# A change to a kernel

A Trainium2 kernel in raw Bass. Each change is traced through the code before it is run; then its result is given, and at the end why.

## The inputs

The reference program's inputs, by name, type and shape:

~~~text
x: float32 [2, 256, 256]
fside_BxSxS_0: float32 [2, 256, 256]
ctx_1024: float32 [2, 4096, 256]
L0_xattn_Wq: float32 [256, 256]
L0_xattn_bq: float32 [256]
L0_xattn_Wk: float32 [256, 256]
L0_xattn_bk: float32 [256]
L0_xattn_Wv: float32 [256, 256]
L0_xattn_bv: float32 [256]
L0_xattn_Wp: float32 [256, 256]
L0_xattn_bp: float32 [256]
L0_attn_q_w: float32 [256, 256]
L0_attn_q_b: float32 [256]
L0_attn_k_w: float32 [256, 256]
L0_attn_k_b: float32 [256]
L0_attn_v_w: float32 [256, 256]
L0_attn_v_b: float32 [256]
L0_attn_o_w: float32 [256, 256]
L0_attn_o_b: float32 [256]
L0_ffn_w1s: float32 [256, 1024]
L0_ffn_w2s: float32 [256, 1024]
L0_ffn_w3s: float32 [1024, 256]
L0_ffn_W1: float32 [8, 256, 1024]
L0_ffn_W2: float32 [8, 256, 1024]
L0_ffn_W3: float32 [8, 1024, 256]
L0_ffn_Wg: float32 [256, 8]
L1_xattn_w_q: float32 [256, 256]
L1_xattn_b_q: float32 [256]
L1_xattn_w_k: float32 [256, 256]
L1_xattn_b_k: float32 [256]
L1_xattn_w_v: float32 [256, 256]
L1_xattn_b_v: float32 [256]
L1_xattn_w_o: float32 [256, 256]
L1_xattn_b_o: float32 [256]
L1_attn_Wqkv: float32 [768, 256]
L1_attn_bqkv: float32 [768]
L1_attn_Wout: float32 [256, 256]
L1_attn_bout: float32 [256]
L1_attn_Wimp: float32 [1, 256]
L1_attn_bimp: float32 [1]
L1_attn_Walpha: float32 [16, 256]
L1_attn_balpha: float32 [16]
L1_attn_spike_threshold: float32 []
L1_attn_log_k: float32 [16]
L1_attn_qk_scale: float32 []
L1_ffn_W_r: float32 [256, 256]
L1_ffn_W_k: float32 [256, 256]
L1_ffn_W_v: float32 [256, 256]
L1_ffn_mu_r: float32 [256]
L1_ffn_mu_k: float32 [256]
L2_xattn_Wq: float32 [256, 256]
L2_xattn_bq: float32 [256]
L2_xattn_Aq: float32 [16, 256]
L2_xattn_Bq: float32 [256, 16]
L2_xattn_Wf: float32 [512, 256]
L2_xattn_bf: float32 [512]
L2_xattn_Af: float32 [16, 256]
L2_xattn_Bf: float32 [512, 16]
L2_xattn_Wp: float32 [256, 256]
L2_xattn_bp: float32 [256]
L2_xattn_Ap: float32 [16, 256]
L2_xattn_Bp: float32 [256, 16]
L2_attn_W_in: float32 [256, 1024]
L2_attn_conv_w: float32 [512, 1, 4]
L2_attn_conv_b: float32 [512]
L2_attn_W_x: float32 [512, 33]
L2_attn_W_dt: float32 [512, 1]
L2_attn_b_dt: float32 [512]
L2_attn_A_log: float32 [16]
L2_attn_D: float32 [512]
L2_attn_W_out: float32 [512, 256]
L2_ffn_Wg: float32 [256, 8]
L2_ffn_W1: float32 [8, 256, 1024]
L2_ffn_b1: float32 [8, 1024]
L2_ffn_W2: float32 [8, 1024, 256]
L2_ffn_b2: float32 [8, 256]
L3_xattn_q_w: float32 [256, 256]
L3_xattn_k_w: float32 [256, 256]
L3_xattn_norm_w: float32 [256]
L3_xattn_gate_w: float32 [256, 256]
L3_xattn_gate_b: float32 [256]
L3_attn_Wq: float32 [256, 512]
L3_attn_Wk: float32 [256, 512]
L3_attn_Wv: float32 [256, 512]
L3_attn_Wo: float32 [512, 256]
L3_ffn_Wq: float32 [256, 256]
L3_ffn_Wk_c: float32 [256, 64]
L3_ffn_Wv_c: float32 [256, 64]
L3_ffn_Wk: float32 [64, 256]
L3_ffn_Wv: float32 [64, 256]
L3_ffn_Wo: float32 [256, 256]
L3_ffn_W_shared_in: float32 [256, 1024]
L3_ffn_W_shared_out: float32 [512, 256]
L3_ffn_W1_shared: float32 [256, 1024]
L3_ffn_W2_experts: float32 [8, 512, 256]
L3_ffn_Wg_gate: float32 [256, 2]
L3_ffn_We_gate: float32 [256, 8]
L3_ffn_group_bias: float32 [2]
L3_ffn_expert_bias: float32 [8]
L3_ffn_norm1_w: float32 [256]
L3_ffn_norm2_w: float32 [256]
~~~

## The kernel

This version passes the check below. Parts that the changes do not touch are left out, as marked.

~~~python
from contextlib import ExitStack, contextmanager
import concourse.bass as bass
import numpy as np
from concourse import mybir
F32 = mybir.dt.float32
ACT = mybir.ActivationFunctionType
ALU = mybir.AluOpType
AX = mybir.AxisListType
P = 128
B = 2
T = 256
C = 256
H = 16
KC = C // P
NT = B * T // P
NTOK = B * T
TB = T // P
S = 4096
ST = S // P
E = 8
FF = 1024
FC = FF // P
MASKED = -1.0e30
# ... lines 24 to 32 left out
    def __init__(self, engine, done):
        self.engine, self.done, self.n = engine, done, 0
# ... lines 35 to 38 left out
class Pool:
    def __init__(self, nc, es, prefix):
        self.nc, self.es, self.prefix = nc, es, prefix
    def sb(self, name, shape, dt=F32):
        return self.es.enter_context(self.nc.sbuf_tensor(f"{self.prefix}_{name}", shape, dt))
    def ps(self, name, shape, dt=F32):
        return self.es.enter_context(self.nc.psum_tensor(f"{self.prefix}_{name}", shape, dt))
@contextmanager
def pool(nc, prefix):
    with ExitStack() as es:
        yield Pool(nc, es, prefix)
def load(nc, pairs):
    with stage(nc, "loaded_sp", "loaded_act") as (block, loaded_sp, loaded_act):
        @block.sync
        def _(sp):
            for dst, src in pairs[0::2]:
                sp.dma_start(dst, src).then_inc(loaded_sp, 16)
            sp.wait_ge(loaded_sp, 16 * len(pairs[0::2]))
        @block.scalar
        def _(act):
            for dst, src in pairs[1::2]:
                act.dma_start(dst, src).then_inc(loaded_act, 16)
            if pairs[1::2]:
                act.wait_ge(loaded_act, 16 * len(pairs[1::2]))
def normalize(nc, K, X, xn, xnT, eps, rms=False, w=None):
# ... lines 64 to 69 left out
        shift = p.sb("shift", [P, NT])
# ... lines 71 to 104 left out
            def _(act):
                act.wait_ge(var_ready, 1)
                nc.scalar.activation(sd[:], var[:], ACT.Sqrt).then_inc(sd_ready, 1)
# ... lines 108 to 114 left out
                        last = nc.tensor.transpose(psT[:, k, t * P:(t + 1) * P], xn[:, t, k * P:(k + 1) * P], K["ident"])
                last.then_inc(turned, 1)
def gemms(nc, K, jobs, ring=4):
    with pool(nc, f"gem{nc.next_id()}") as p:
        banks = p.ps("banks", [P, ring, 512])
        turn = [sum(1 for j in jobs[:n] if j[4] == jobs[n][4]) for n in range(len(jobs))]
# ... lines 121 to 123 left out
            def view(n):
                return banks[0:jobs[n][0], n % ring, 0:jobs[n][1]]
# ... lines 126 to 133 left out
                            last = nc.tensor.transpose(view(n)[:, at:at + rows.shape[0]], rows, K["ident"])
# ... lines 135 to 154 left out
def vcopy(nc, dst):
    return lambda ps, step: nc.vector.tensor_copy(dst, ps)
def scopy(nc, dst):
    return lambda ps, step: nc.scalar.copy(dst, ps)
def vadd(nc, dst, other):
    return lambda ps, step: nc.vector.tensor_tensor(dst, ps, other, ALU.add)
def vbias(nc, dst, bias):
    return lambda ps, step: nc.vector.tensor_scalar(dst, ps, bias, None, ALU.add)
def sbias(nc, dst, bias):
    return lambda ps, step: nc.scalar.activation(dst, ps, ACT.Identity, bias=bias)
def project_T(W, n_out, xT, evac, engine, cols=NTOK, kc=KC):
    return [(P, cols, [(W[:, k, m * P:(m + 1) * P], xT[:, k, 0:cols]) for k in range(kc)], evac(m), engine)
            for m in range(n_out // P)]
def project_rows(W, n_out, xT, evac, engine, bias=None, tiles=NT, kc=KC, ones=None):
    extra = [(ones, bias)] if bias is not None else []
    return [(P, n_out, [(xT[:, k, t * P:(t + 1) * P], W[:, k, 0:n_out]) for k in range(kc)] + extra, evac(t), engine)
            for t in range(tiles)]
def over_heads(x, nh):
    return x.unsqueeze(1).to_broadcast([P, nh, x.shape[1]])
def attention(nc, K, groups, nh, scale, key_tiles, mask):
    HP = P // nh
    D = HP // 2
    G = len(groups)
    PAIRS = nh // 2
    CB = key_tiles // 2
    UNITS = CB * PAIRS
    SLOTS = 3
    NP = 3
    with pool(nc, f"att{nc.next_id()}") as p:
        psS = p.ps("psS", [P, SLOTS, 2, 512])
        psO = p.ps("psO", [P, 512])
        psM = p.ps("psM", [P, 512])
        parts = p.sb("parts", [P, nh, 2 * CB])
        mpads = [p.sb(f"mpad{i}", [P, TB, P]) for i in range(2)]
        qB = p.sb("qB", [P, 2, T])
        probs = p.sb("probs", [P, NP, 2, 512])
        OT = p.sb("OT", [P, T])
        rec = p.sb("rec", [P, T])
        if mask:
            mska = p.sb("mska", [P, 2, 512])
            mskb = p.sb("mskb", [P, 2, 2, 512])
        with stage(nc, "dve_step", "scores_ready", "max_taken", "masked", "max_ready", "max_turned",
# ... lines 197 to 207 left out
                def free_slot(n):
                    if n >= SLOTS:
                        kind, g, u = order[n - SLOTS]
                        pe.wait_ge(probs_ready if kind else max_taken, g * UNITS + u + 1)
# ... lines 212 to 230 left out
                        last = nc.tensor.transpose(psM[:, t * P:(t + 1) * P], mpads[g % 2][:, t, :], K["ident"])
# ... lines 232 to 275 left out
            def _(dve):
# ... lines 277 to 287 left out
                            step(nc.vector.tensor_tensor(mska[:], src, over_heads(K["mask_q"].rearrange("p s n -> p (s n)"), 2), ALU.add))
# ... lines 289 to 302 left out
                def shift(g):
                    dve.wait_ge(max_turned, g + 1)
                    nc.vector.tensor_tensor(qB[:, g % 2, :], psM[:, 0:T], groups[g][0], ALU.add).then_inc(shifted, 1)
                def add_mask(g):
                    for u in range(UNITS):
                        n, w = place[1, g, u], g * UNITS + u
                        dve.wait_ge(scores_ready, n + 1)
                        if w >= 2:
                            dve.wait_ge(probs_ready, w - 1)
                        nc.vector.tensor_tensor(mskb[:, w % 2, :, :], psS[:, n % SLOTS, :, :],
                                                over_heads(K["mask_k"].rearrange("p s n -> p (s n)"), 2), ALU.add).then_inc(masked, 1)
                def copy_o(g):
                    dve.wait_ge(probs_used, (g + 1) * UNITS)
                    if g:
                        dve.wait_ge(out_ready, g)
                    nc.vector.tensor_copy(OT[:], psO[:, 0:T]).then_inc(o_copied, 1)
                def divide(g):
                    dve.wait_ge(sums_ready, g + 1)
                    if g:
                        dve.wait_ge(out_ready, g)
                    nc.vector.reciprocal(rec[:], psM[:, 0:T]).then_inc(sums_used, 1)
                    dve.wait_ge(sums_used, g + 1)
                    nc.vector.tensor_tensor(groups[g][3], OT[:], rec[:], ALU.mult).then_inc(out_ready, 1)
# ... lines 326 to 337 left out
            def _(act):
                for g in range(G):
                    for u in range(UNITS):
                        n, w = place[1, g, u], g * UNITS + u
                        if w >= NP:
                            act.wait_ge(probs_used, w - NP + 1)
                        if mask:
                            act.wait_ge(masked, w + 1)
                            src = mskb[:, w % 2, :, :]
                        else:
# ... lines 348 to 353 stand in the diff
        n = sum(int(np.prod(shape[1:])) for _, shape in self.specs.values())
        self.tile = p.sb("weights", [P, n])
        cut = [n * i // 4 for i in range(5)]
        load(nc, [(self.tile[:, a:b], arrays[name][:, a:b]) for a, b in zip(cut, cut[1:]) if b > a])
    def __getitem__(self, key):
        at, shape = self.specs[key]
        n = int(np.prod(shape[1:]))
        view = self.tile[0:shape[0], at:at + n]
        if len(shape) == 3:
            view = view.rearrange("p (k n) -> p k n", k=shape[1])
        return view
def add_to_residual(nc, K, X, W, attT, kc, bias):
    gemms(nc, K, project_rows(W, C, attT, lambda t: vadd(nc, X[:, t, :], X[:, t, :]), "v",
                           bias=bias, kc=kc, ones=K["ones"][0:1, :]))
def alibi_attention(nc, K, X, arrays, specs):
    with pool(nc, "l0a") as p:
        w = Weights(nc, p, "L0_attn", arrays, specs)
        xn = p.sb("xn", [P, NT, C])
        xnT = p.sb("xnT", [P, KC, NTOK])
        qT = p.sb("qT", [P, 4, NTOK])
        kT = p.sb("kT", [P, 4, NTOK])
        v = p.sb("v", [P, NT, 512])
        attT = p.sb("attT", [P, 4, NTOK])
# ... lines 377 to 385 left out
def self_attend(nc, K, qT, kT, v, attT, nh, mask, k_tokens=T):
    chunks = H // nh
    groups = []
    for b in range(B):
        for c in range(chunks):
            def values(kt, b=b, c=c):
                return v[:, b * TB + kt, c * P:(c + 1) * P]
            groups.append((qT[:, c, b * T:(b + 1) * T], kT[:, c, b * T:(b + 1) * T], values, attT[:, c, b * T:(b + 1) * T]))
    attention(nc, K, groups, nh, float(C // H) ** -0.5, TB, mask)
def turn_all(K, rows, tiles, width, evac, engine):
    return [(P, P * min(4, tiles), [("turn", rows[:, t0 + t, k * P:(k + 1) * P], t * P) for t in range(min(4, tiles))],
# ... lines 397 to 490 stand in the diff
        w = Weights(nc, p, "L2_xattn", arrays, specs)
        xn = p.sb("xn", [P, NT, C])
        xnT = p.sb("xnT", [P, KC, NTOK])
        side = p.sb("side", [P, NT, C])
        sideT = p.sb("sideT", [P, KC, NTOK])
        qT = p.sb("qT", [P, 4, NTOK])
        kT = p.sb("kT", [P, 4, NTOK])
        v = p.sb("v", [P, NT, 512])
        attT = p.sb("attT", [P, 4, NTOK])
# ... lines 500 to 509 left out
        jobs = []
        for W, Bm, lo, xT, dst, bias in ((w["q"], w["Bq"], lowq, xnT, qT, w["bq"]), (w["k"], w["Bk"], lowf, sideT, kT, w["bk"])):
# ... lines 512 to 525 left out
def complex_attention(nc, K, X, arrays, specs):
    with pool(nc, "l3a") as p:
        w = Weights(nc, p, "L3_attn", arrays, specs)
        xn = p.sb("xn", [P, NT, C])
        xnT = p.sb("xnT", [P, KC, NTOK])
        qT = p.sb("qT", [P, 8, NTOK])
        kT = p.sb("kT", [P, 8, NTOK])
        v = p.sb("v", [P, NT, 1024])
        attT = p.sb("attT", [P, 8, NTOK])
# ... lines 535 to 546 left out
        xnT = p.sb("xnT", [P, KC, NTOK])
# ... lines 548 to 587 left out
        xnT = p.sb("xnT", [P, KC, NTOK])
# ... lines 589 to 593 left out
        at = p.sb("at", [P, NT, E])
        first = p.sb("first", [P, NT])
# ... lines 596 to 701 left out
            xnT = p1.sb("xnT", [P, KC, NTOK])
# ... lines 703 to 792 left out
            R = p1.sb("R", [P, H, 512])
# ... lines 794 to 838 left out
                        step(nc.vector.tensor_tensor(A[:, h, :], A[:, h, :], K["mask_q"].rearrange("p s n -> p (s n)"), ALU.add))
# ... lines 840 to 860 left out
                    def _(act):
                        for i in range(4):
                            act.wait_ge(shifted, i + 1)
                            nc.scalar.activation(A[:, 4 * i:4 * i + 4, :], A[:, 4 * i:4 * i + 4, :], ACT.Exp).then_inc(exp_ready, 1)
# ... lines 865 to 882 left out
        xnT = p.sb("xnT", [P, KC, NTOK])
# ... lines 884 to 895 left out
        cx = p.sb("cx", [P, ST, C])
        cxT = p.sb("cxT", [P, KC, S])
# ... lines 898 to 926 left out
                    def _(act):
                        act.wait_ge(top_ready, 2)
                        nc.scalar.activation(sc[:], sc[:], ACT.Exp, bias=top[:, 0:1], scale=1.0 / 16.0, accum_out=tot[:]).then_inc(exp_ready, 1)
                        act.wait_ge(exp_ready, 1)
# ... lines 931 to 943 left out
def state_space(nc, K, X, arrays, specs):
    DI = 2 * C
    CH = DI // P
    NS = 16
# ... lines 948 to 950 left out
        xnT = p.sb("xnT", [P, KC, NTOK])
# ... lines 952 to 956 left out
        raw = p.sb("raw", [P, CH, NTOK])
# ... lines 958 to 987 left out
            def _(act):
                step = Steps(act, act_step)
                step(nc.scalar.activation(delta[:], raw[:], ACT.Abs))
                step(nc.scalar.activation(delta[:], delta[:], ACT.Exp, scale=-1.0))
                nc.scalar.activation(delta[:], delta[:], ACT.Ln, bias=K["ones"][:, 0:1]).then_inc(soft_ready, 1)
# ... lines 993 to 1017 left out
                            last = nc.tensor.matmul(ps[:, s % 2, :], K["ident"][0:n, r:r + 1].to_broadcast([n, P]), xp[:, :], start=True, stop=True)
# ... lines 1019 to 1026 left out
                            nc.tensor.matmul(psY[:, m, :], K["ident"], hc[:, i % 3, :], start=s == 0, stop=s == NS - 1).then_inc(summed, 1)
                @block.scalar
                def _(act):
                    for i in range(NS * CH):
                        if i >= 3:
                            act.wait_ge(states_ready, 2 * (i - 2))
                        nc.scalar.activation(decay[:, i % 3, :], delta[:, i % CH, :], ACT.Exp, scale=A[:, i // CH:i // CH + 1]).then_inc(decay_ready, 1)
# ... lines 1034 to 1061 left out
                        step(nc.vector.scalar_tensor_tensor(out=yT[:, m, :], in0=xs[:, m, :], scalar=w["D"][:, m:m + 1], in1=psY[:, m, :],
                                                            op0=ALU.mult, op1=ALU.add))
# ... lines 1064 to 1069 left out
        xnT = p.sb("xnT", [P, KC, NTOK])
        W1 = [p.sb(f"W1_{i}", [P, KC, FF]) for i in range(2)]
        W2 = [p.sb(f"W2_{i}", [P, FC, C]) for i in range(2)]
        score = p.sb("score", [P, E, NT])
# ... lines 1074 to 1076 left out
        scores = p.sb("scores", [P, E, NTOK])
# ... lines 1078 to 1096 left out
                    nc.vector.scalar_tensor_tensor(out=junk[:, 1, :], in0=scores[:, e, :], scalar=score[:, e, t:t + 1], in1=w["before"][:, t, :],
                                                   op0=ALU.is_equal, op1=ALU.mult, accum_out=same[:, e, t:t + 1]).then_inc(counted, 1)
# ... lines 1099 to 1104 left out
        place = p.sb("place", [P, NT, P])
# ... lines 1106 to 1108 left out
        rows = p.sb("rows", [P, C])
# ... lines 1110 to 1140 left out
                                last = nc.tensor.transpose(psP[:, t, :], place[:, t, :], K["ident"])
# ... lines 1142 to 1155 left out
                            nc.tensor.matmul(psR[:, :], K["ones"][0:1, :], b2[0:1, i * C:(i + 1) * C], start=False, stop=True).then_inc(rows_ready, 1)
# ... lines 1157 to 1214 left out
            xnT = p1.sb("xnT", [P, KC, NTOK])
            lowk = p1.sb("lowk", [64, 1, NTOK])
            lowv = p1.sb("lowv", [64, 1, NTOK])
            qT = p1.sb("qT", [P, 4, NTOK])
            kT = p1.sb("kT", [P, 4, NTOK])
            v = p1.sb("v", [P, NT, 512])
            attT = p1.sb("attT", [P, 4, NTOK])
# ... lines 1222 to 1268 left out
            def _(dve):
                nc.vector.tensor_tensor(X[:], X[:], s1[:], ALU.add).then_inc(added, 1)
                dve.wait_ge(added, 1)
def group_weights(nc, p, logit, gate):
    G, EG = 2, E // 2
    names = ("gmax", "gsum", "gp", "emax", "esum", "ep", "prob", "rank", "cmp")
    shapes = ((P, NT), (P, NT), (P, NT, G), (P, NT, G), (P, NT, G), (P, NT, E), (P, NT, E), (P, NT, E), (P, NT, E))
    gmax, gsum, gp, emax, esum, ep, prob, rank, cmp = (p.sb(n, list(s)) for n, s in zip(names, shapes))
    with stage(nc, "dve_step", "shifted", "exp_ready") as (block, dve_step, shifted, exp_ready):
        @block.scalar
        def _(act):
            act.wait_ge(shifted, 2)
            nc.scalar.activation(gp[:], gp[:], ACT.Exp).then_inc(exp_ready, 1)
            nc.scalar.activation(ep[:], ep[:], ACT.Exp).then_inc(exp_ready, 1)
        @block.vector
        def _(dve):
# ... lines 1285 to 1296 left out
            V.tensor_tensor(by_group(ep), by_group(ep), each(flat(emax), EG), ALU.subtract).then_inc(shifted, 1)
# ... lines 1298 to 1332 left out
    ("L3_ffn", rope_and_groups),
]
def build(nc, x, out, arrays, specs, layers=None):
    with pool(nc, "top") as p:
        X = p.sb("X", [P, NT, C])
# ... lines 1338 to 1343 stand in the diff
                layer(nc, K, X, arrays, specs)
        with stage(nc, "stored") as (block, stored):
            @block.sync
            def _(sp):
                for t in range(NT):
                    sp.dma_start(out[t // TB, (t % TB) * P:(t % TB + 1) * P, :], X[:, t, :]).then_inc(stored, 16)
                sp.wait_ge(stored, 16 * NT)
def chunks(w):
    k, n = w.shape
    if k <= P:
        return w.reshape(k, 1, n)
    return w.reshape(k // P, P, n).transpose(1, 0, 2)
def pad_heads(w, d=16, fill=0.0):
    lead = w.shape[:-1]
    out = np.zeros(lead + (w.shape[-1] // d, 2 * d), np.float32)
    out[..., :d] = w.reshape(lead + (-1, d))
    out[..., d] = fill
    return out.reshape(lead + (-1,))
def column(v):
    return v.reshape(-1, P).T
def row(v):
    return v.reshape(1, -1)
# ... lines 1366 to 1377 left out
def constants():
    i = np.arange(P)
    q, k = np.arange(T)[:, None], np.arange(T)[None, :]
    mask_q = np.where(k <= q, 0.0, MASKED).astype(np.float32)
    return {
        "ident": np.eye(P, dtype=np.float32),
# ... lines 1384 to 1389 stand in the diff
def alibi_tables():
    slopes = np.array([2.0 ** (-8.0 / H) * (2.0 ** (-8.0 / H)) ** i for i in range(H)], np.float32)
    pos = np.tile(np.arange(T, dtype=np.float32), B)
    q = np.zeros((H, 32, NTOK), np.float32)
    k = np.zeros((H, 32, NTOK), np.float32)
# ... lines 1395 to 1399 left out
def layouts(i):
# ... lines 1401 to 1403 left out
    return {
        "consts": constants(),
        "L0_attn": {
            "q": chunks(pad_heads(i["L0_attn_q_w"].T)), "k": chunks(pad_heads(i["L0_attn_k_w"].T)),
            "v": chunks(pad_heads(i["L0_attn_v_w"].T)), "o": chunks(pad_heads(i["L0_attn_o_w"]).T),
            "bq": column(pad_heads(i["L0_attn_q_b"])), "bk": column(pad_heads(i["L0_attn_k_b"], fill=1.0)),
            "bv": row(pad_heads(i["L0_attn_v_b"], fill=1.0)), "bo": row(i["L0_attn_o_b"]),
# ... lines 1411 to 1426 stand in the diff
        },
        "L1_attn": {
            "qk": chunks(i["L1_attn_Wqkv"][:2 * C].T), "v": chunks(i["L1_attn_Wqkv"][2 * C:].T), "o": chunks(i["L1_attn_Wout"].T),
            "gates": chunks(np.concatenate([i["L1_attn_Walpha"], i["L1_attn_Wimp"]]).T),
# ... lines 1431 to 1484 left out
    at, spec = 0, {}
# ... lines 1486 to 1492 left out
    arrays, specs = {}, {}
    for name, blocks in layouts(inputs).items():
        if layers is not None and name not in layers and name != "consts":
            continue
        arrays[name], specs[name] = pack(blocks)
# ... lines 1498 to 1514 left out
    arrays, specs = lay_out({k: _np.asarray(v) for k, v in inputs.items()})
# ... lines 1516 to 1520 left out
~~~

## The check

Each version is built for the chip and then run in the instruction-level simulator with its race detector on. The run must end, and the outputs must be finite and agree with the reference within bounds. A version can fail by a data race, a semaphore race, a deadlock, NaN or inf, wrong values, a read of memory that it has not written, or a refusal by the build. The simulator fills memory that was never written with NaN and refuses most reads of bytes that still belong to an earlier tile.

## Change 1, to the kernel above

~~~diff
--- before.py
+++ after.py
@@ -348,6 +348,326 @@
                             act.wait_ge(scores_ready, n + 1)
                             src = psS[:, n % SLOTS, :, :]
                         nc.scalar.activation(probs[:, w % NP, :, :], src, ACT.Exp, scale=scale).then_inc(probs_ready, 1)
+BF16 = mybir.dt.bfloat16
+Q_PARTS = (0, 0, 0, 1, 1, 2)
+K_PARTS = (0, 1, 2, 0, 1, 0)
+D = C // H
+STACK = 6 * D
+SHIFT = STACK
+PLAIN_ROWS = STACK + 3
+def store_parts(nc, K, jobs):
+    with pool(nc, f"prt{nc.next_id()}") as p:
+        RING = 4
+        banks = p.ps("banks", [P, RING, 512])
+        left = p.sb("left", [P, RING, 512])
+        parts = p.sb("parts", [P, RING, 3, 512], BF16)
+        with stage(nc, "product_ready", "first_ready", "rest_ready", "second_ready", "third_ready", "stored") as \
+                (block, product_ready, first_ready, rest_ready, second_ready, third_ready, stored):
+            @block.tensor
+            def _(pe):
+                for n, (m, w, terms, _, _) in enumerate(jobs):
+                    if n >= RING:
+                        pe.wait_ge(rest_ready, n - RING + 1)
+                    for i, term in enumerate(terms):
+                        if term[0] == "turn":
+                            _, rows, at = term
+                            last = nc.tensor.transpose(banks[0:m, n % RING, at:at + rows.shape[0]], rows, K["ident"])
+                        else:
+                            last = nc.tensor.matmul(banks[0:m, n % RING, 0:w], *term, start=i == 0, stop=i == len(terms) - 1)
+                    last.then_inc(product_ready, 1)
+            @block.scalar
+            def _(act):
+                for n, (m, w, _, bias, _) in enumerate(jobs):
+                    act.wait_ge(product_ready, n + 1)
+                    if n >= RING:
+                        act.wait_ge(stored, 16 * (n - RING + 1))
+                    dst, src = parts[0:m, n % RING, 0, 0:w], banks[0:m, n % RING, 0:w]
+                    if bias is None:
+                        nc.scalar.copy(dst, src).then_inc(first_ready, 1)
+                    else:
+                        nc.scalar.activation(dst, src, ACT.Identity, bias=bias).then_inc(first_ready, 1)
+            @block.vector
+            def _(dve):
+                def third(n):
+                    m, w = jobs[n][0:2]
+                    dve.wait_ge(second_ready, n + 1)
+                    nc.vector.tensor_tensor(parts[0:m, n % RING, 2, 0:w], left[0:m, n % RING, 0:w], parts[0:m, n % RING, 1, 0:w],
+                                            ALU.subtract).then_inc(third_ready, 1)
+                for n, (m, w, _, bias, _) in enumerate(jobs):
+                    dve.wait_ge(first_ready, n + 1)
+                    if n >= RING:
+                        dve.wait_ge(third_ready, n - RING + 1)
+                    dst, src, first = left[0:m, n % RING, 0:w], banks[0:m, n % RING, 0:w], parts[0:m, n % RING, 0, 0:w]
+                    if bias is None:
+                        nc.vector.tensor_tensor(dst, src, first, ALU.subtract).then_inc(rest_ready, 1)
+                    else:
+                        nc.vector.scalar_tensor_tensor(out=dst, in0=src, scalar=bias, in1=first, op0=ALU.add, op1=ALU.subtract).then_inc(rest_ready, 1)
+                    if n:
+                        third(n - 1)
+                third(len(jobs) - 1)
+            @block.gpsimd
+            def _(gp):
+                for n, (m, w, _, _, _) in enumerate(jobs):
+                    gp.wait_ge(rest_ready, n + 1)
+                    nc.gpsimd.tensor_copy(parts[0:m, n % RING, 1, 0:w], left[0:m, n % RING, 0:w]).then_inc(second_ready, 1)
+            @block.sync
+            def _(sp):
+                for n, (m, w, _, _, dst) in enumerate(jobs):
+                    sp.wait_ge(third_ready, n + 1)
+                    sp.dma_start(dst, parts[0:m, n % RING, :, 0:w]).then_inc(stored, 16)
+                sp.wait_ge(stored, 16 * len(jobs))
+def key_pieces(dst, scratch, h, cols):
+    return [(dst[i * D:(i + 1) * D], scratch[part, h * D:(h + 1) * D, cols]) for i, part in enumerate(K_PARTS)]
+def query_pieces(dst, scratch, cols):
+    return [(dst[i * D:(i + 1) * D], scratch[part, :, cols].rearrange("(h d) n -> d h n", d=D)) for i, part in enumerate(Q_PARTS)]
+class LongItem:
+    heads = 1
+    def __init__(self, n, key_tiles, q, qB, k, v):
+        self.n, self.key_tiles, self.q, self.qB, self.k, self.v = n, key_tiles, q, qB, k, v
+        self.full = key_tiles // 8
+        self.tail = key_tiles % 8
+        self.units = -(-key_tiles // 4)
+        self.parts = self.full + (1 if self.tail else 0)
+    def maxima(self, s):
+        if s < TB * self.full:
+            t, c = s // self.full, s % self.full
+            q = self.q[:, t * P:(t + 1) * P]
+            mms = [(i * 512, q, self.k[:, c * 1024 + i * 512:c * 1024 + (i + 1) * 512]) for i in range(2)]
+            return mms, (lambda ps: ps, lambda parts: parts[:, t, c:c + 1])
+        w = self.tail * P
+        mms = [(t * 512, self.q[:, t * P:(t + 1) * P], self.k[:, self.full * 1024:self.full * 1024 + w]) for t in range(TB)]
+        return mms, (lambda ps: ps.rearrange("p (t n) -> p t n", t=TB)[:, :, 0:w], lambda parts: parts[:, :, self.full])
+    def tiles(self, s):
+        return range(4 * s, min(4 * s + 4, self.key_tiles))
+    def scores(self, s):
+        return [(i * T, self.k[:, kt * P:(kt + 1) * P], self.qB) for i, kt in enumerate(self.tiles(s))]
+    def values(self, s):
+        return [(i * T, self.v(kt), kt % 4, kt < 4, kt >= self.key_tiles - 4) for i, kt in enumerate(self.tiles(s))]
+    def combine(self):
+        return [("comb", self.n % 4)]
+class PairItem:
+    heads = 2
+    units = 1
+    parts = 1
+    def __init__(self, n, q, qB, k, v):
+        self.n, self.q, self.qB2, self.k, self.v = n, q, qB, k, v
+        self.qB = qB
+    def maxima(self, s):
+        mms = [(j * 512 + t * T, self.q[:, j * T + t * P:j * T + (t + 1) * P], self.k[:, j * T:(j + 1) * T])
+               for j in range(2) for t in range(TB)]
+        return mms, (lambda ps: ps.rearrange("p (i n) -> p i n", n=T), lambda parts: parts[:, :, 0])
+    def scores(self, s):
+        return [(j * 512 + kt * T, self.k[:, j * T + kt * P:j * T + (kt + 1) * P], self.qB2[:, j * T:(j + 1) * T])
+                for j in range(2) for kt in range(TB)]
+    def values(self, s):
+        return [(j * 512 + kt * T, self.v(j, kt), 2 * j + kt, True, True) for j in range(2) for kt in range(TB)]
+    def combine(self):
+        return [(f"comb{j}", (2 * self.n + j) % 4) for j in range(2)]
+def stacked_attention(nc, K, items, outs, scale, mask=False, key_loads=None, lead=2):
+    N, n = len(items), items[0].units
+    G = N * n
+    COLS = items[0].heads * TB
+    PARTS = items[0].parts
+    GROUP = 4 // items[0].heads
+    R = items[0].qB.shape[0]
+    SLOTS, NP, MR = 3, 3, 4
+    ahead = n + lead
+    order = [("max", a) for a in range(min(ahead, G))]
+    for g in range(G):
+        if g + ahead < G:
+            order.append(("max", g + ahead))
+        order.append(("score", g))
+    place = {unit: i for i, unit in enumerate(order)}
+    with pool(nc, f"sta{nc.next_id()}") as p:
+        psS = p.ps("psS", [P, SLOTS, 1024])
+        psO = p.ps("psO", [P, 2, T])
+        psM = p.ps("psM", [P, 512])
+        parts = p.sb("parts", [P, COLS, PARTS])
+        neg = p.sb("neg", [P, COLS])
+        rest = p.sb("rest", [P, COLS])
+        split = p.sb("split", [P, MR, COLS, 3], BF16)
+        probs = p.sb("probs", [P, NP, 1024])
+        OT = p.sb("OT", [P, T])
+        NT4 = p.sb("NT4", [P, T])
+        rec = p.sb("rec", [P, T])
+        if mask:
+            mska = p.sb("mska", [P, 1024])
+            mskb = p.sb("mskb", [P, 2, 1024])
+        with stage(nc, "dve_step", "unit_ready", "max_taken", "masked", "max_split", "max_turned", "shifted", "probs_ready",
+                   "probs_used", "o_copied", "combined", "n_copied", "sums_ready", "sums_read", "out_ready",
+                   "keys0", "keys1", "keys2") as \
+                (block, dve_step, unit_ready, max_taken, masked, max_split, max_turned, shifted, probs_ready,
+                 probs_used, o_copied, combined, n_copied, sums_ready, sums_read, out_ready, *keys):
+            def group_of(h):
+                return h // GROUP
+            @block.sync
+            def _(sp):
+                if key_loads is None:
+                    return
+                for i in range(N):
+                    if i >= 3:
+                        sp.wait_ge(unit_ready, place["score", (i - 2) * n - 1] + 1)
+                    for dst, src in key_loads(i):
+                        sp.dma_start(dst, src).then_inc(keys[i % 3], 16)
+            @block.tensor
+            def _(pe):
+                def free_slot(at):
+                    if at >= SLOTS:
+                        kind, u = order[at - SLOTS]
+                        pe.wait_ge(max_taken if kind == "max" else (masked if mask else probs_ready), u + 1)
+                def emit(kind, u):
+                    at = place[kind, u]
+                    free_slot(at)
+                    item, s = items[u // n], u % n
+                    mms = item.maxima(s)[0] if kind == "max" else item.scores(s)
+                    for col, lhsT, rhs in mms:
+                        last = nc.tensor.matmul(psS[:, at % SLOTS, col:col + rhs.shape[1]], lhsT, rhs, start=True, stop=True)
+                    last.then_inc(unit_ready, 1)
+                def maxima(u):
+                    if key_loads is not None and u % n == 0:
+                        i = u // n
+                        pe.wait_ge(keys[i % 3], 16 * len(key_loads(i)) * (i // 3 + 1))
+                    emit("max", u)
+                def values(u):
+                    pe.wait_ge(probs_ready, u + 1)
+                    for col, v, group, first, final in items[u // n].values(u % n):
+                        last = nc.tensor.matmul(psO[32 * group:32 * group + 32, 0, :], v, probs[:, u % NP, col:col + T],
+                                                start=first, stop=final)
+                    last.then_inc(probs_used, 1)
+                def combine(h):
+                    pe.wait_ge(o_copied, h + 1)
+                    for comb, row in items[h].combine():
+                        last = nc.tensor.matmul(psO[32 * row:32 * row + 32, 1, :], K[comb], OT[:], start=True, stop=True)
+                    last.then_inc(combined, 1)
+                    if (h + 1) % GROUP == 0:
+                        g = group_of(h)
+                        pe.wait_ge(n_copied, g + 1)
+                        pe.wait_ge(shifted, min(h + 2 + (n == 1), N))
+                        nc.tensor.matmul(psM[:, 0:T], K["sel32"], NT4[:], start=True, stop=True).then_inc(sums_ready, 1)
+                def turn(h):
+                    pe.wait_ge(max_split, h + 1)
+                    done = group_count(h - 1)
+                    if done:
+                        pe.wait_ge(sums_read, done)
+                    if h:
+                        pe.wait_ge(shifted, h)
+                    for c in range(COLS):
+                        last = nc.tensor.matmul(psM[SHIFT:SHIFT + 3, c * P:(c + 1) * P], split[:, h % MR, c, :], K["ident16"], start=True, stop=True)
+                    last.then_inc(max_turned, 1)
+                def group_count(h):
+                    last_combined = ((h + 1) * n - 2) // n - 1 if h >= 0 else -1
+                    return max(0, (last_combined + 1) // GROUP)
+                for u in range(min(ahead, G)):
+                    maxima(u)
+                turn(0)
+                for g in range(G):
+                    if g + ahead < G:
+                        maxima(g + ahead)
+                    if g % n == 0:
+                        pe.wait_ge(shifted, g // n + 1)
+                    emit("score", g)
+                    if g >= 1:
+                        h = (g - 1) // n
+                        if (g - 1) % n == 0 and h:
+                            combine(h - 1)
+                        values(g - 1)
+                    if (g + 1) % n == 0 and (g + 1) // n < N:
+                        turn((g + 1) // n)
+                if n == 1 and N > 1:
+                    combine(N - 2)
+                values(G - 1)
+                combine(N - 1)
+            @block.vector
+            def _(dve):
+                step = Steps(dve, dve_step)
+                def take(u):
+                    at = place["max", u]
+                    dve.wait_ge(unit_ready, at + 1)
+                    item = items[u // n]
+                    view, into = item.maxima(u % n)[1]
+                    src = psS[:, at % SLOTS, :]
+                    if mask:
+                        if u:
+                            dve.wait_ge(max_split, u)
+                        nc.vector.tensor_tensor(mska[:].rearrange("p (j n) -> p j n", j=2), src.rearrange("p (j n) -> p j n", j=2),
+                                                over_heads(K["mask_q"].rearrange("p s n -> p (s n)"), 2), ALU.add).then_inc(max_taken, 1)
+                        dve.wait_ge(max_taken, u + 1)
+                        src = mska[:]
+                        step(nc.vector.tensor_reduce(into(parts), view(src), AX.X, ALU.max))
+                    else:
+                        nc.vector.tensor_reduce(into(parts), view(src), AX.X, ALU.max).then_inc(max_taken, 1)
+                    if (u + 1) % n == 0:
+                        h = u // n
+                        dve.wait_ge(max_taken, u + 1)
+                        if h >= MR:
+                            dve.wait_ge(max_turned, h - MR + 1)
+                        m = split[:, h % MR, :, :]
+                        step(nc.vector.tensor_reduce(neg[:], parts[:], AX.X, ALU.max, negate=True))
+                        step(nc.vector.tensor_copy(m[:, :, 0], neg[:]))
+                        step(nc.vector.tensor_tensor(rest[:], neg[:], m[:, :, 0], ALU.subtract))
+                        step(nc.vector.tensor_copy(m[:, :, 1], rest[:]))
+                        nc.vector.tensor_tensor(m[:, :, 2], rest[:], m[:, :, 1], ALU.subtract).then_inc(max_split, 1)
+                def shift(h):
+                    dve.wait_ge(max_turned, h + 1)
+                    nc.vector.tensor_copy(items[h].qB[SHIFT:SHIFT + 3, :], psM[SHIFT:SHIFT + 3, 0:COLS * P]).then_inc(shifted, 1)
+                def copy_o(h):
+                    dve.wait_ge(probs_used, (h + 1) * n)
+                    if h:
+                        dve.wait_ge(combined, h)
+                    nc.vector.tensor_copy(OT[:], psO[:, 0, :]).then_inc(o_copied, 1)
+                def divide(h):
+                    g = group_of(h)
+                    dve.wait_ge(combined, h + 1)
+                    if g:
+                        dve.wait_ge(out_ready, g)
+                    nc.vector.tensor_copy(NT4[:], psO[:, 1, :]).then_inc(n_copied, 1)
+                    dve.wait_ge(sums_ready, g + 1)
+                    nc.vector.reciprocal(rec[:], psM[:, 0:T]).then_inc(sums_read, 1)
+                    dve.wait_ge(sums_read, g + 1)
+                    dve.wait_ge(n_copied, g + 1)
+                    nc.vector.tensor_tensor(outs[g], NT4[:], rec[:], ALU.mult).then_inc(out_ready, 1)
+                def mask_scores(g):
+                    dve.wait_ge(unit_ready, place["score", g] + 1)
+                    if g >= 2:
+                        dve.wait_ge(probs_ready, g - 1)
+                    nc.vector.tensor_tensor(mskb[:, g % 2, :].rearrange("p (j n) -> p j n", j=2),
+                                            psS[:, place["score", g] % SLOTS, :].rearrange("p (j n) -> p j n", j=2),
+                                            over_heads(K["mask_k"].rearrange("p s n -> p (s n)"), 2), ALU.add).then_inc(masked, 1)
+                for u in range(min(ahead, G)):
+                    take(u)
+                shift(0)
+                for g in range(G):
+                    h = (g - 1) // n
+                    ends = g >= 1 and (g - 1) % n == 0 and h
+                    if ends:
+                        copy_o(h - 1)
+                    if g + ahead < G:
+                        take(g + ahead)
+                    if mask:
+                        mask_scores(g)
+                    if ends and h % GROUP == 0:
+                        divide(h - 1)
+                    if (g + 1) % n == 0 and (g + 1) // n < N:
+                        shift((g + 1) // n)
+                if n == 1 and N > 1:
+                    copy_o(N - 2)
+                    if (N - 1) % GROUP == 0:
+                        divide(N - 2)
+                copy_o(N - 1)
+                divide(N - 1)
+            @block.scalar
+            def _(act):
+                for g in range(G):
+                    if g >= NP:
+                        act.wait_ge(probs_used, g - NP + 1)
+                    cols = T * len(items[g // n].values(g % n))
+                    if mask:
+                        act.wait_ge(masked, g + 1)
+                        src = mskb[:, g % 2, 0:cols]
+                    else:
+                        act.wait_ge(unit_ready, place["score", g] + 1)
+                        src = psS[:, place["score", g] % SLOTS, 0:cols]
+                    nc.scalar.activation(probs[:, g % NP, 0:cols], src, ACT.Exp, scale=scale).then_inc(probs_ready, 1)
 class Weights:
     def __init__(self, nc, p, name, arrays, specs):
         self.specs = specs[name]
@@ -397,94 +717,100 @@
              evac(k, t0), engine) for t0 in range(0, tiles, 4) for k in range(width // P)]
 def cross_attention(nc, K, X, arrays, specs, name):
     raw = name == "L0_xattn"
+    KT = ST + (TB if raw else 0)
+    scrq = nc.dram_tensor(f"{name}_queries", (3, C, NTOK), BF16, kind="Internal").ap()
+    scrk = nc.dram_tensor(f"{name}_keys", (3, C, KT * P), BF16, kind="Internal").ap()
     with pool(nc, name) as p:
         w = Weights(nc, p, name, arrays, specs)
-        KT = ST + (TB if raw else 0)
-        qT = p.sb("qT", [P, 4 * NTOK])
         attT = p.sb("attT", [P, 4 * NTOK])
-        cx = p.sb("cx", [P, ST, C])
-        qc = p.sb("qc", [P, T])
-        oc = p.sb("oc", [P, T])
-        kc = p.sb("kc", [P, KT * P])
-        vc = p.sb("vc", [P, KT, P])
+        V = p.sb("V", [P, KT, 512])
+        V4 = V[:].rearrange("p t (h d) -> p t h d", h=H)
+        qA = p.sb("qA", [PLAIN_ROWS, H, T], BF16)
+        qB = p.sb("qB", [PLAIN_ROWS, H, T], BF16)
+        oc = p.sb("oc", [P, 4, T])
         with pool(nc, name + "q") as p1:
             xn = p1.sb("xn", [P, NT, C])
             xnT = p1.sb("xnT", [P, KC, NTOK])
             normalize(nc, K, X, xn, xnT, 1e-5)
-            gemms(nc, K, project_T(w["q"], 512, xnT, lambda m: vbias(nc, qT[:, m * NTOK:(m + 1) * NTOK], w["bq"][:, m:m + 1]), "v"))
-        if raw:
-            sk = p.sb("sk", [P, 4 * NTOK])
-            sv = p.sb("sv", [P, NT * 512])
-            with pool(nc, name + "s") as p1:
-                side = p1.sb("side", [P, NT, C])
-                sideT = p1.sb("sideT", [P, KC, NTOK])
-                load(nc, [(side[:, t, :], arrays["fside"][t // TB, (t % TB) * P:(t % TB + 1) * P, :]) for t in range(NT)])
-                gemms(nc, K, turn_all(K, side, NT, C, lambda k, t0: vcopy(nc, sideT[:, k, :]), "v"))
-                gemms(nc, K, project_T(w["k"], 512, sideT, lambda m: vbias(nc, sk[:, m * NTOK:(m + 1) * NTOK], w["bk"][:, m:m + 1]), "v")
-                      + project_rows(w["v"], 512, sideT, lambda t: scopy(nc, sv[:, t * 512:(t + 1) * 512]), "s",
-                                     bias=w["bv"], ones=K["ones"][0:1, :]))
-        else:
-            cxT = p.sb("cxT", [P, KC, S])
-            wk = p.sb("wk", [P, KC, P])
-            wv = p.sb("wv", [P, KC, P])
-            bk = p.sb("bk", [P, 1])
-            bv = p.sb("bv", [1, P])
-        with stage(nc, "cleared") as (block, cleared):
+            store_parts(nc, K, [(P, NTOK, [(w["q"][:, k, m * P:(m + 1) * P], xnT[:, k, :]) for k in range(KC)], w["bq"][:, m:m + 1],
+                                 scrq[:, m * P:(m + 1) * P, :].rearrange("s p n -> p s n")) for m in range(KC)])
+        with stage(nc, "cleared", "qcleared") as (block, cleared, qcleared):
             @block.vector
             def _(dve):
-                nc.vector.memset(vc[:], 0.0).then_inc(cleared, 1)
+                nc.vector.memset(V[:], 0.0).then_inc(cleared, 1)
                 dve.wait_ge(cleared, 1)
-                nc.vector.memset(vc[:].rearrange("p t (h d) -> p t h d", h=4)[:, :, :, 16], 1.0).then_inc(cleared, 1)
+                nc.vector.memset(V4[:, :, :, D], 1.0).then_inc(cleared, 1)
                 dve.wait_ge(cleared, 2)
+            @block.gpsimd
+            def _(gp):
+                nc.gpsimd.memset(qA[SHIFT:SHIFT + 3], 0.0).then_inc(qcleared, 1)
+                gp.wait_ge(qcleared, 1)
         with nc.Fori(0, B) as b:
-            ctx_b = arrays["ctx"][bass.ds(b, 1)].rearrange("o (p n) c -> p (o n) c", p=P)
-            load(nc, [(cx[:, n:n + 8, :], ctx_b[:, n:n + 8, :]) for n in range(0, ST, 8)])
-            if not raw:
-                gemms(nc, K, [job for n in range(0, ST, 4) for job in (
-                    (P, 512, [("turn", cx[:, n + t, 0:P], t * P) for t in range(4)], vcopy(nc, cxT[:, 0, n * P:(n + 4) * P]), "v"),
-                    (P, 512, [("turn", cx[:, n + t, P:C], t * P) for t in range(4)], scopy(nc, cxT[:, 1, n * P:(n + 4) * P]), "s"))])
-            with nc.Fori(0, 4) as c:
-                with stage(nc, "staged") as (block, staged):
-                    @block.vector
-                    def _(dve):
-                        nc.vector.tensor_copy(qc[:], qT[:, bass.ds(c * NTOK + b * T, T)]).then_inc(staged, 1)
-                        if raw:
-                            nc.vector.tensor_copy(kc[:, S:S + T], sk[:, bass.ds(c * NTOK + b * T, T)]).then_inc(staged, 1)
-                            for t in range(TB):
-                                nc.vector.tensor_copy(vc[:, ST + t, :], sv[:, bass.ds((b * TB + t) * 512 + c * P, P)]).then_inc(staged, 1)
-                            for j in range(4):
-                                nc.vector.tensor_copy(vc[:, 0:ST, 32 * j:32 * j + 16],
-                                                      cx[:, :, bass.ds(c * 64 + j * 16, 16)]).then_inc(staged, 1)
-                            dve.wait_ge(staged, 8)
-                        else:
-                            for k in range(KC):
-                                nc.vector.tensor_copy(wk[:, k, :], w["k"][:, k, bass.ds(c * P, P)]).then_inc(staged, 1)
-                                nc.vector.tensor_copy(wv[:, k, :], w["v"][:, k, bass.ds(c * P, P)]).then_inc(staged, 1)
-                            nc.vector.tensor_copy(bk[:], w["bk"][:, bass.ds(c, 1)]).then_inc(staged, 1)
-                            nc.vector.tensor_copy(bv[:], w["bv"][:, bass.ds(c * P, P)]).then_inc(staged, 1)
-                            dve.wait_ge(staged, 7)
+            with pool(nc, name + "b") as p1:
+                cx = p1.sb("cx", [P, ST, C])
+                ctx_b = arrays["ctx"][bass.ds(b, 1)].rearrange("o (p n) c -> p (o n) c", p=P)
+                loads = [(cx[:, n:n + 8, :], ctx_b[:, n:n + 8, :]) for n in range(0, ST, 8)]
                 if raw:
-                    gemms(nc, K, [(P, 512, [("turn", vc[:, n + t, :], t * P) for t in range(4)],
-                                   (scopy if n % 8 else vcopy)(nc, kc[:, n * P:(n + 4) * P]), "s" if n % 8 else "v")
-                                  for n in range(0, ST, 4)])
+                    side = p1.sb("side", [P, TB, C])
+                    sideT = p1.sb("sideT", [P, KC, T])
+                    loads.append((side[:], arrays["fside"][bass.ds(b, 1)].rearrange("o (t p) c -> p (o t) c", p=P)))
+                cols = bass.ds(b * T, T)
+                load(nc, loads + query_pieces(qA, scrq, cols) + query_pieces(qB, scrq, cols))
+                def keys_at(k, n, m):
+                    return scrk[:, k * P:(k + 1) * P, n * P:(n + m) * P].rearrange("s p n -> p s n")
+                def into_values(t):
+                    return lambda ps, step: nc.vector.tensor_copy(V4[:, t, :, 0:D], ps.rearrange("p (h d) -> p h d", h=H))
+                ones = K["ones"][0:1, :]
+                if raw:
+                    gemms(nc, K, turn_all(K, side, TB, C, lambda k, t0: vcopy(nc, sideT[:, k, :]), "v"))
+                    gemms(nc, K, project_rows(w["v"], C, sideT, lambda t: into_values(ST + t), "v", bias=w["bv"], tiles=TB, ones=ones))
+                    with stage(nc, "by_dve", "by_act", "by_pool") as (block, by_dve, by_act, by_pool):
+                        cuts = (0, ST * 3 // 8, ST * 3 // 4, ST)
+                        def piece(i):
+                            s = slice(cuts[i], cuts[i + 1])
+                            return V4[:, s, :, 0:D], cx[:, s, :].rearrange("p t (h d) -> p t h d", h=H)
+                        @block.vector
+                        def _(dve):
+                            nc.vector.tensor_copy(*piece(0)).then_inc(by_dve, 1)
+                            dve.wait_ge(by_dve, 1)
+                        @block.scalar
+                        def _(act):
+                            nc.scalar.copy(*piece(1)).then_inc(by_act, 1)
+                            act.wait_ge(by_act, 1)
+                        @block.gpsimd
+                        def _(gp):
+                            nc.gpsimd.tensor_copy(*piece(2)).then_inc(by_pool, 1)
+                            gp.wait_ge(by_pool, 1)
+                    store_parts(nc, K, [(P, 512, [("turn", cx[:, n + t, k * P:(k + 1) * P], t * P) for t in range(4)], None, keys_at(k, n, 4))
+                                        for n in range(0, ST, 4) for k in range(KC)]
+                                + [(P, T, [(w["k"][:, k, m * P:(m + 1) * P], sideT[:, k, :]) for k in range(KC)], w["bk"][:, m:m + 1],
+                                    keys_at(m, ST, TB)) for m in range(KC)])
                 else:
-                    ones = K["ones"][0:1, :]
-                    jobs = []
-                    for n in range(0, ST, 4):
-                        jobs.append((P, 512, [(wk[:, k, :], cxT[:, k, n * P:(n + 4) * P]) for k in range(KC)],
-                                     sbias(nc, kc[:, n * P:(n + 4) * P], bk[:, 0:1]), "s"))
-                        jobs.append((P, 512, [term for t in range(4) for term in (
-                            (cxT[:, 0, (n + t) * P:(n + t + 1) * P], wv[:, 0, :], t * P, True, False),
-                            (cxT[:, 1, (n + t) * P:(n + t + 1) * P], wv[:, 1, :], t * P, False, False),
-                            (ones, bv[:], t * P, False, True))],
-                            vcopy(nc, vc[:, n:n + 4, :].rearrange("p t d -> p (t d)")), "v"))
-                    gemms(nc, K, jobs)
-                attention(nc, K, [(qc[:], kc[:], lambda kt: vc[:, kt, :], oc[:])], 4, 0.25, KT, False)
-                with stage(nc, "kept") as (block, kept):
-                    @block.vector
-                    def _(dve):
-                        nc.vector.tensor_copy(attT[:, bass.ds(c * NTOK + b * T, T)], oc[:]).then_inc(kept, 1)
-                        dve.wait_ge(kept, 1)
+                    cxT = p1.sb("cxT", [P, KC, S])
+                    gemms(nc, K, [job for n in range(0, ST, 4) for job in (
+                        (P, 512, [("turn", cx[:, n + t, 0:P], t * P) for t in range(4)], vcopy(nc, cxT[:, 0, n * P:(n + 4) * P]), "v"),
+                        (P, 512, [("turn", cx[:, n + t, P:C], t * P) for t in range(4)], scopy(nc, cxT[:, 1, n * P:(n + 4) * P]), "s"))])
+                    gemms(nc, K, project_rows(w["v"], C, cxT, into_values, "v", bias=w["bv"], tiles=ST, ones=ones))
+                    store_parts(nc, K, [(P, 512, [(w["k"][:, k, m * P:(m + 1) * P], cxT[:, k, n * P:(n + 4) * P]) for k in range(KC)],
+                                         w["bk"][:, m:m + 1], keys_at(m, n, 4)) for n in range(0, ST, 4) for m in range(KC)])
+            with pool(nc, name + "a") as p1:
+                kst = [p1.sb(f"kst{i}", [PLAIN_ROWS, KT * P], BF16) for i in range(3)]
+                with stage(nc, "ones_ready") as (block, ones_ready):
+                    @block.gpsimd
+                    def _(gp):
+                        for t in kst:
+                            nc.gpsimd.memset(t[SHIFT:SHIFT + 3], 1.0).then_inc(ones_ready, 1)
+                        gp.wait_ge(ones_ready, 3)
+                items = [LongItem(h, KT, qA[:, h, :], qB[:, h, :], kst[h % 3],
+                                  lambda kt, h=h: V[:, kt, 32 * h:32 * h + 32]) for h in range(H)]
+                stacked_attention(nc, K, items, [oc[:, g, :] for g in range(4)], 0.25,
+                                  key_loads=lambda i: key_pieces(kst[i % 3], scrk, i, slice(0, KT * P)))
+            with stage(nc, "kept") as (block, kept):
+                @block.vector
+                def _(dve):
+                    for g in range(4):
+                        nc.vector.tensor_copy(attT[:, bass.ds(b * T + g * NTOK, T)], oc[:, g, :]).then_inc(kept, 1)
+                    dve.wait_ge(kept, 4)
         add_to_residual(nc, K, X, w["o"], attT[:].rearrange("p (c n) -> p c n", c=4), 4, w["bo"])
 def lora_attention(nc, K, X, arrays, specs):
     with pool(nc, "l2x") as p:
@@ -1338,6 +1664,13 @@
         const = Weights(nc, p, "consts", arrays, specs)
         K = {k: const[k] for k in specs["consts"]}
         K["sel"] = {32: K["sel32"], 64: K["sel64"]}
+        ident16 = p.sb("ident16", [P, P], BF16)
+        K["ident16"] = ident16[:]
+        with stage(nc, "converted") as (block, converted):
+            @block.vector
+            def _(dve):
+                nc.vector.tensor_copy(ident16[:], K["ident"]).then_inc(converted, 1)
+                dve.wait_ge(converted, 1)
         load(nc, [(X[:, t, :], x[t // TB, (t % TB) * P:(t % TB + 1) * P, :]) for t in range(NT)])
         for name, layer in LAYERS:
             if layers is None or name in layers:
@@ -1384,6 +1717,9 @@
         "sel32": (i[:, None] == i[None, :] // 32 * 32 + 16).astype(np.float32),
         "sel64": (i[:, None] == i[None, :] // 64 * 64 + 32).astype(np.float32),
         "ones": np.ones((P, P), np.float32),
+        "comb": (i[:, None] % 32 == i[None, :32]).astype(np.float32),
+        "comb0": ((i[:, None] % 32 == i[None, :32]) & (i[:, None] < 64)).astype(np.float32),
+        "comb1": ((i[:, None] % 32 == i[None, :32]) & (i[:, None] >= 64)).astype(np.float32),
         "mask_q": chunks(mask_q),
         "mask_k": chunks(np.ascontiguousarray(mask_q.T)),
     }
@@ -1411,16 +1747,12 @@
             "q_table": q_table, "k_table": k_table,
         },
         "L0_xattn": {
-            "q": chunks(pad_heads(i["L0_xattn_Wq"])), "k": chunks(pad_heads(i["L0_xattn_Wk"])),
-            "v": chunks(pad_heads(i["L0_xattn_Wv"])), "o": chunks(pad_heads(i["L0_xattn_Wp"].T).T),
-            "bq": column(pad_heads(i["L0_xattn_bq"])), "bk": column(pad_heads(i["L0_xattn_bk"], fill=1.0)),
-            "bv": row(pad_heads(i["L0_xattn_bv"], fill=1.0)), "bo": row(i["L0_xattn_bp"]),
+            "q": chunks(i["L0_xattn_Wq"]), "k": chunks(i["L0_xattn_Wk"]), "v": chunks(i["L0_xattn_Wv"]), "o": chunks(pad_heads(i["L0_xattn_Wp"].T).T),
+            "bq": column(i["L0_xattn_bq"]), "bk": column(i["L0_xattn_bk"]), "bv": row(i["L0_xattn_bv"]), "bo": row(i["L0_xattn_bp"]),
         },
         "L1_xattn": {
-            "q": chunks(pad_heads(i["L1_xattn_w_q"].T)), "k": chunks(pad_heads(i["L1_xattn_w_k"].T)),
-            "v": chunks(pad_heads(i["L1_xattn_w_v"].T)), "o": chunks(pad_heads(i["L1_xattn_w_o"]).T),
-            "bq": column(pad_heads(i["L1_xattn_b_q"])), "bk": column(pad_heads(i["L1_xattn_b_k"], fill=1.0)),
-            "bv": row(pad_heads(i["L1_xattn_b_v"], fill=1.0)), "bo": row(i["L1_xattn_b_o"]),
+            "q": chunks(i["L1_xattn_w_q"].T), "k": chunks(i["L1_xattn_w_k"].T), "v": chunks(i["L1_xattn_w_v"].T), "o": chunks(pad_heads(i["L1_xattn_w_o"]).T),
+            "bq": column(i["L1_xattn_b_q"]), "bk": column(i["L1_xattn_b_k"]), "bv": row(i["L1_xattn_b_v"]), "bo": row(i["L1_xattn_b_o"]),
         },
         "L0_ffn": {
             "gate": chunks(i["L0_ffn_Wg"]), "iota_less": np.broadcast_to(np.arange(E, dtype=np.float32) - E, (P, 1, E)),
~~~

### Trace

1. Inventory, in diff order.
 - `store_parts`: PSUM `banks` (4 banks), SBUF `left` and `parts` (ring of 4), six semaphores plus the DMA semaphore `stored`.
 - `key_pieces`, `query_pieces`, `LongItem`, `PairItem`: slices of bf16 stacks with 96 rows plus 3 shift rows.
 - `stacked_attention`: `psS` 6 banks, `psO` 1, `psM` 1; `split`, `probs`, `OT`, `NT4`, `rec`; semaphores `keys0..2` and others.
 - `cross_attention`: DRAM `scrq` and `scrk`, SBUF `V`, `qA`, `qB`, `oc`, `cx`, `cxT`, `kst`.
 - `build`: `ident16`. Constants `comb`, `comb0`, `comb1`. Unpadded q, k, v weights.

2. Space. `psS` takes 3·1024·4 = 12288 B per partition, six banks; with `psO` and `psM` that makes eight. For SBUF in the non-raw layer during `store_parts`: V 65536, qA+qB 16384, oc 4096, attT 8192, weights about 12300, X 4096, constants about 6800, cx+cxT 65536, left+parts 20480. This is about 203400 B against about 208 KiB, so it fits with over 9 KB left. The raw layer has a larger V (69632) but no `cxT`.

3. Shapes and legality. KT is 34 (raw) or 32. Raw: full = 4, tail = 2, units = 9; s = 0..7 gives (t, c), and s = 8 writes columns 0:256 and 512:768, exactly what the view reads. Non-raw: 8 units, no tail. Contraction is over 99 rows: 0..95 from DMA, 96..98 from `memset` (zeros in `qA`, ones in `kst`) or from `shift` (`qB`). Each is written before the first matmul that reads it. Output starts at 0/32/64/96 are legal column tiles. Pool touches SBUF only, and every Vector instruction has at most one PSUM input.

4. Does `combine` destroy an open accumulation in `psO`? Its start=True clears bits over the whole bank in its quadrant, including `psO[:, 0]`. It runs at `(g - 1) % n == 0`, before `values(g - 1)`: the former item is finished and the new one has not begun. The data in `psO[:, 1]` of other rows survives. For kt = 0..3 every quadrant gets first=True, and for raw kt = 30..33 hits groups 2, 3, 0, 1 with final=True. No sum is lost.

5. Do Vector and PE meet in the `psO` bank? `copy_o(h)` waits `probs_used` at (h+1)n, and PE stops at `pe.wait_ge(o_copied, h + 1)` before writing again. `divide` reads `psO[:, 1]` after `combined`; for the fourth head PE stops at `pe.wait_ge(n_copied, g + 1)` before the next `values`. Both are closed by those waits.

6. `psM`. `turn(h)` waits `shifted` h and `sums_read` for the groups already issued: with n = 8 and h = 4, `group_count(3)` gives last_combined = 30//8 − 1 = 2, so 0 groups. `combine(3)` follows at g = 33; it waits for `shifted` 5, which Vector provides at g = 31. `turn(5)` at g = 39 has group_count(4) = (38//8 − 1 + 1)//4 = 1 and waits for `sums_read` 1. Counts agree.

7. Is there a cycle in the slots of `psS`? In steady order, max(g+ahead) reuses the slot of score(g−2), which Scalar releases; score(g) reuses that of max(g−1+ahead), taken by Vector in step g−1. Probs g waits for `probs_used` g−2, signalled by `values(g-3)` in step g−2. On the last trip, `values(G - 1)`, `combine(N - 1)` and Vector's `copy_o`, `divide` match. No cycle appears.

8. Key ring. Item 3 reuses `kst[0]` after score 1·n−1, item 0's last. PE's wait of 96 on `keys0` precedes that score, so item 3's increments cannot start before that wait has passed. Six DMAs are in flight on the semaphore, but the wait asks for all six. Item 2's first max falls at g = n−2, and its load needs no earlier wait. The count is sound.

9. Split buffers. `neg`, `rest` and `m` are chained through `step`. `split[:, h % 4]` at h = 4 waits `max_turned` 1. `OT` waits for `combined`; `NT4` and `rec` for `out_ready`. Each reuse has its wait.

10. `store_parts`, compute engines. For job 4: PE waits `rest_ready` 1, so Vector's read of bank 0 is over, and Scalar's came before it. Vector's `left` slot waits `third_ready` 1, which follows Pool's read. Pool's write of `parts[.., 1, ..]` follows `rest_ready` 5, hence `first_ready` 5, hence Scalar's wait on `stored`. All three parts therefore lean on one line for the DMA's read.

11. That line is `act.wait_ge(stored, 16 * (n - RING + 1))`. SP runs `sp.wait_ge(third_ready, n + 1)`, then `sp.dma_start(dst, parts[0:m, n % RING, :, 0:w]).then_inc(stored, 16)`, with no wait for an earlier DMA's completion. Job 4 waits for 16, meaning job 0 has left slot 0. Do jobs 1, 2 and 3 have to be later than that wait? Their products need only free ring slots, so PE, Scalar, Vector and Pool carry them through and SP can issue all three DMAs while DMA 0 is in flight.

12. The semaphore can thus hold increments of DMAs 0, 1, 2 and 3 when the wait for 16 is tested. The Trainium skill's DMA page says each engine of a transfer posts its own +1, completion is not FIFO per issuing engine, and two in-flight DMAs sharing one semaphore can pass a wait before the earlier has landed; it asks for one semaphore per in-flight slot. Sharing SP's queue does not order them. Scalar may overwrite slot 0 while DMA 0 still reads it.

13. Is the ring ever reused? The query call has KC = 2 jobs, so n never reaches 4 and only the final total wait is used. The key call in `L0_xattn` has 8·2 + 2 = 18 jobs; in `L1_xattn` 16. There n = 4 is reached. A middle trip, n = 10, waits for 112 while DMAs 6 to 9 can be open; the last raw trip, n = 17, waits for 224 with 14 to 16 possibly open.

14. Remaining places. The six q·k partial products pair `Q_PARTS` with `K_PARTS` properly, leaving only tiny terms out. `attT` chunk g holds heads 4g..4g+3, as `pad_heads` of the output weight expects. The scratch reads in `load` come after the final `sp.wait_ge(stored, 16 * len(jobs))`, a total and so unambiguous. `ident16` is converted before any layer.

15. Weighing. Slots, banks, counts and values in the attention hold. The one fault is the wait on `stored`, which different DMAs' increments can meet. It exists by construction from job 4 of the first key call, and the slot overwrite is its consequence. The forecast is a semaphore race, with doubt only over whether the detector treats one queue's DMAs as ordered.

Verdict before the run: it fails with a semaphore race (chance of passing: 32 in 100).

### Result

The version failed with a semaphore race.

~~~text
SemaphoreRace: Activation (I-686) waits for semaphore $141 stored >= 16, which can be met by SP (I-855) (incremented it to 16) and also by SP (I-859) (incremented it to 48): on hardware the wait may pass after either.
~~~

## Trying a fix

Steps 11 to 13 found this fault. Activation's I-686 is job 4's wait for 16 on `stored`; SP's I-855 and I-859 raise that shared count to 16 and 48. Each ring slot needs its own semaphore, counted by its own DMAs, while transfers stay overlapped.

~~~diff
--- before.py
+++ after.py
@@ -362,6 +362,7 @@
         left = p.sb("left", [P, RING, 512])
         parts = p.sb("parts", [P, RING, 3, 512], BF16)
-        with stage(nc, "product_ready", "first_ready", "rest_ready", "second_ready", "third_ready", "stored") as \
-                (block, product_ready, first_ready, rest_ready, second_ready, third_ready, stored):
+        with stage(nc, "product_ready", "first_ready", "rest_ready", "second_ready", "third_ready",
+                   "stored0", "stored1", "stored2", "stored3") as \
+                (block, product_ready, first_ready, rest_ready, second_ready, third_ready, *stored):
             @block.tensor
             def _(pe):
@@ -381,5 +382,5 @@
                     act.wait_ge(product_ready, n + 1)
                     if n >= RING:
-                        act.wait_ge(stored, 16 * (n - RING + 1))
+                        act.wait_ge(stored[n % RING], 16 * (n // RING))
                     dst, src = parts[0:m, n % RING, 0, 0:w], banks[0:m, n % RING, 0:w]
                     if bias is None:
@@ -415,6 +416,7 @@
                 for n, (m, w, _, _, dst) in enumerate(jobs):
                     sp.wait_ge(third_ready, n + 1)
-                    sp.dma_start(dst, parts[0:m, n % RING, :, 0:w]).then_inc(stored, 16)
-                sp.wait_ge(stored, 16 * len(jobs))
+                    sp.dma_start(dst, parts[0:m, n % RING, :, 0:w]).then_inc(stored[n % RING], 16)
+                for i in range(min(RING, len(jobs))):
+                    sp.wait_ge(stored[i], 16 * len(jobs[i::RING]))
 def key_pieces(dst, scratch, h, cols):
     return [(dst[i * D:(i + 1) * D], scratch[part, h * D:(h + 1) * D, cols]) for i, part in enumerate(K_PARTS)]
~~~

Job n waits for every earlier DMA of its slot. DMA n follows `third_ready` n + 1, hence that wait, so no uncounted increment can meet it. Final totals are 80, 80, 64, 64 for 18 jobs, 64 each for 16, and 16, 16 for two. Three more semaphores are a small risk. The attention's `keys` waits count whole items in separate slots and appear sound; a fault hidden behind the first stop remains the main doubt. Chance of passing: 77 in 100.

The patched version passed the check.

The pass confirms that no increment outside a slot's own count can now meet Scalar's wait, and that the attention hid no second fault in this check; the patched version was not run on a chip. The patch cures the fault. It gives up no overlap, since DMAs of different slots may still be in flight together, and costs three more semaphores per stage of `store_parts`. No other printed place needs the same mend.

## Why change 1 failed

The rule is on the Trainium skill's DMA page: completion is not FIFO per issuing engine, and in-flight DMAs sharing a semaphore can fill one another's count. Before the change, the printed DMA waits were for totals, which leave nothing uncounted. A chip could be harmed too: by that page's rule Scalar may overwrite slot 0 while DMA 0 still reads it (not run).

The trace in hindsight. Steps 11 and 12 decided it, and the cause is right. Four statements reach one DMA too far, because `third(n - 1)` stands after `dve.wait_ge(first_ready, n + 1)`, which needs Scalar past its own wait for job n.
- Step 11, "SP can issue all three DMAs", and step 12, "DMAs 0, 1, 2 and 3": before job 4's wait only 0, 1 and 2 can be issued.
- Step 13, "DMAs 6 to 9 can be open": with the wait at 112, DMA 9 cannot be issued, so 6 to 8.
- Step 13, "14 to 16 possibly open": with the wait at 224, DMA 16 cannot be issued, so 13 to 15.

The first result settles step 15's doubt for this wait: here the detector does not take the increments of one queue's DMAs as ordered. Step 1's "six semaphores plus the DMA semaphore" is a miscount without effect: the stage of `store_parts` names six in all, five and `stored`.

To carry over. When a ring of DMA buffers is added, list which DMAs can be issued before each reuse wait; if one that the wait does not count increments the semaphore waited on, and is not ordered after the increments that the wait counts, the count does not show that the slot's own DMA is finished.
